# A change to a kernel

A Trainium2 kernel in Tile for eight cores. Each change is traced through the code before it is run; then its result is given, and at the end why.

## The inputs

From the reference program:

~~~python
kernel_name = 'mk_adj_ffn_d1_adj_r2_56a2d4'
~~~

The reference program's inputs, by name, type and shape, before any split over the cores:

~~~text
x: bfloat16 [8, 1024, 128]
adj: bfloat16 [8, 1024, 1024]
nodemask: bfloat16 [8, 1024]
L0_gnn_weight: bfloat16 [5, 128, 128]
L0_gnn_w_ih: bfloat16 [384, 128]
L0_gnn_w_hh: bfloat16 [384, 128]
L0_gnn_b_ih: bfloat16 [384]
L0_gnn_b_hh: bfloat16 [384]
L0_ffn_Wr: bfloat16 [128, 8]
L0_ffn_br: bfloat16 [8]
L0_ffn_W1: bfloat16 [8, 128, 256]
L0_ffn_b1: bfloat16 [8, 256]
L0_ffn_W2: bfloat16 [8, 256, 128]
L0_ffn_b2: bfloat16 [8, 128]
L0_ffn_gamma: bfloat16 [128]
L0_ffn_beta: bfloat16 [128]
~~~

## The kernel

This version passes the check below. Lines that stand in the diff are not repeated here, as marked.

~~~python
import math
from concourse import bass, mybir
from concourse.kernels.custom_comms.operand import get_peer_info
from concourse.libnrt import PhysicalAddress, logical_to_physical_core_id
from concourse.masks import make_identity
ACT = mybir.ActivationFunctionType
ALU = mybir.AluOpType
AX = mybir.AxisListType
ENG = mybir.EngineType
BF = mybir.dt.bfloat16
F32 = mybir.dt.float32
U32 = mybir.dt.uint32
P = 128
N = 1024
NB = 8
NC = 4
CW = 256
E = 8
L = 5
CORES = [list(range(8))]
LN_EPS = 1e-5
EXP_LN_SET = "natural_log_exp_and_others"
def input_shard_spec():
    shard = ("core_a", "core_b", "hbm")
    return {
        "x": (shard, None, None),
        "adj": (shard, None, None),
        "nodemask": (shard, None),
    }
def chip_core(arm, rank):
    logical = arm.logical - arm.logical % 8 + rank
    return PhysicalAddress.from_phys(logical_to_physical_core_id(logical, arm.node_id_4), node_id=arm.node_id_4)
def send(nc, cc, arm, c, every, mine, out_v):
    rank = arm.logical % 8
    if rank:
        to = get_peer_info(arm.pa, chip_core(arm, 0))
        cc.remote_dma(
            every[:, rank, :], mine, remote_sem=cc.sems[c],
            pid=to.peer_pid, routing_id=to.peer_routing_id, dma_engine_mask=to.peer_dma_mask,
        )
        return
    cc.wait_entry_barrier(synchronizes=[every[:]])
    nc.sync.dma_start(out_v[c][:, 0], mine)
    inc = sum(bin(get_peer_info(chip_core(arm, r), arm.pa).peer_dma_mask).count("1") for r in range(1, 8))
    cc.wait_inc(cc.sems[c], inc, acquire=[every[:]])
    nc.sync.dma_start(out_v[c][:, 1:], every[:, 1:])
def kernel(tc, ins, outs):
    nc = tc.nc
    out = outs[0]
    mm = nc.tensor.matmul
    V = nc.vector
    S = nc.scalar
    G = nc.gpsimd
    with (
        tc.sbuf_pool(name="const", bufs=1) as const,
        tc.sbuf_pool(name="work", bufs=2) as work,
        tc.psum_pool(name="psum", bufs=1) as psum,
    ):
        def ps(tag, shape, dt=F32):
            return psum.tile(shape, dt, name="ps" + tag, tag=tag, bufs=2)
        S.preload_act_table_set(EXP_LN_SET)
        load = nc.sync.dma_start
        xs = [const.tile([P, 4, P], BF, name=f"xs{u}") for u in range(2)]
        for u in range(2):
            load(xs[u][:], ins["x"][0].rearrange("(b p) d -> p b d", p=P)[:, 4 * u : 4 * u + 4, :])
        pieces = [(0, 2), (2, 4), (4, 6), (6, 7), (7, 8)]
        adj = [const.tile([P, hi - lo, N], BF, name=f"adj{lo}") for lo, hi in pieces]
        amat = [const.tile([P, hi - lo, N], BF, name=f"amat{lo}") for lo, hi in pieces]
        block = {b: amat[i][:, b - lo, :] for i, (lo, hi) in enumerate(pieces) for b in range(lo, hi)}
        adj_src = ins["adj"][0].rearrange("(b p) j -> p b j", p=P)
        def load_adj(i):
            lo, hi = pieces[i]
            load(adj[i][:], adj_src[:, lo:hi, :])
        wg = [const.tile([P, P], BF, name=f"wg{l}") for l in range(L)]
        wih = const.tile([P, 3, P], BF, name="wih")
        whh = const.tile([P, 3, P], BF, name="whh")
        bias_rows = const.tile([6, P], BF, name="bias_rows")
        load_adj(0)
        load(whh[:], ins["L0_gnn_w_hh"].rearrange("(g c) d -> c g d", c=P))
        load(wih[:], ins["L0_gnn_w_ih"].rearrange("(g c) d -> c g d", c=P))
        load(wg[0][:], ins["L0_gnn_weight"][0])
        load_adj(1)
        load(bias_rows[0:3, :], ins["L0_gnn_b_ih"].rearrange("(g c) -> g c", c=P))
        load(bias_rows[3:6, :], ins["L0_gnn_b_hh"].rearrange("(g c) -> g c", c=P))
        for i in range(2, 5):
            load_adj(i)
        for l in range(1, L):
            load(wg[l][:], ins["L0_gnn_weight"][l])
        rows = const.tile([1, 2 * P + E], BF, name="rows")
        load(rows[:, 0:P], ins["L0_ffn_gamma"][:].unsqueeze(0))
        load(rows[:, P : 2 * P], ins["L0_ffn_beta"][:].unsqueeze(0))
        load(rows[:, 2 * P :], ins["L0_ffn_br"][:].unsqueeze(0))
        wr = const.tile([P, E], BF, name="wr")
# ... lines 94 to 101 stand in the diff
        load(w1[:], ins["L0_ffn_W1"].rearrange("e d f -> d e f"))
        w2 = const.tile([P, E, 2, P], BF, name="w2")
        load(w2[:], ins["L0_ffn_W2"].rearrange("e (g f) d -> f e g d", f=P))
        warm_src = const.tile([P, 512], BF, name="warm_src")
        V.memset(warm_src[:], 0.0)
        ident = const.tile([P, P], BF, name="ident")
        make_identity(nc, ident[:])
        cr = const.tile([P, P + E], BF, name="cr")
        V.tensor_scalar(cr[:, 0:P], ident[:], -1.0 / P, None, op0=ALU.add)
        mean_w = const.tile([P, P], BF, name="mean_w")
        V.memset(mean_w[:], 1.0 / P)
        eps = const.tile([P, 1], F32, name="eps")
        V.memset(eps[:], LN_EPS)
        ones_row = const.tile([1, P], BF, name="ones_row")
        V.memset(ones_row[:], 1.0)
        ones_f = const.tile([P, P], F32, name="ones_f")
# ... lines 118 to 125 stand in the diff
        whhT = const.tile([P, 3, P], BF, name="whhT")
        bias = const.tile([P, 6], F32, name="bias")
        brz = const.tile([P, 2], F32, name="brz")
        b1T = const.tile([P, 2, E], F32, name="b1T")
        gb = const.tile([P, 2 * P], BF, name="gb")
        def warm(n):
            pw = ps("M", [P, 512])
            for i in range(n):
                mm(pw[:], lhsT=warm_src[:, 0:P], rhs=warm_src[:], start=True, stop=True)
        late = []
        def late_weights():
            pb = ps("M", [P, 2, E])
            for g in range(2):
                mm(pb[:, g, :], lhsT=b1r[:, g, :], rhs=ident[0:E, 0:E], start=True, stop=True)
            pc = ps("M", [P, 2 * P + E])
            mm(pc[:, 0 : 2 * P], lhsT=ones_row[:], rhs=rows[:, 0 : 2 * P], start=True, stop=True)
            mm(pc[:, 2 * P :], lhsT=cr[:, 0:P], rhs=wr[:], start=True, stop=True)
            late.extend((pb, pc))
        def late_weights_out():
            pb, pc = late
            V.tensor_copy(b1T[:], pb[:])
            S.copy(gb[:], pc[:, 0 : 2 * P])
            V.tensor_scalar(cr[:, P:], pc[:, 2 * P :], 1.0 / N, None, op0=ALU.mult)
        x1T = [const.tile([P, CW], BF, name=f"x1T{c}") for c in range(NC)]
        hm = [const.tile([P, CW], BF, name=f"hm{c}") for c in range(NC)]
        mcols = [maskT[:, c * CW : (c + 1) * CW] for c in range(NC)]
        def message(l, c, h):
            pm = ps("M", [P, 2, P])
            for k in range(2):
                mm(pm[:, k, :], lhsT=h[c][:, k * P : (k + 1) * P], rhs=wg[l][:], start=True, stop=True)
            ms = work.tile([P, 2, P], BF, name=f"ms{c}")
            return ms, pm
        def message_out(on_dve, ms, pm):
            if on_dve:
                V.tensor_copy(ms[:], pm[:])
            else:
                S.copy(ms[:], pm[:])
        def aggregate(pa, j, c, ms, ks=(0, 1)):
            for k in ks:
                mm(
                    pa[j][:], lhsT=ms[:, k, :], rhs=block[2 * c + k][:, j * 512 : (j + 1) * 512],
                    start=(c == 0 and k == 0), stop=(c == NC - 1 and k == 1),
                )
        def gate_rz(c, h):
            prz = ps("RZ", [P, 2, CW])
            mm(prz[:, 0, :], lhsT=whhT[:, 0, :], rhs=h[c][:], start=True, stop=False, skip_group_check=True)
            mm(prz[:, 1, :], lhsT=whhT[:, 1, :], rhs=h[c][:], start=False, stop=False, skip_group_check=True)
            return prz
        def gate_n(c, h):
            pih = ps("IH", [P, 2, CW])
            mm(pih[:, 1, :], lhsT=whhT[:, 2, :], rhs=h[c][:], start=True, stop=True, skip_group_check=True)
            return pih
        def gate_i(prz, pih, ag):
            mm(prz[:, 0, :], lhsT=wihT[:, 0, :], rhs=ag[:], start=False, stop=False, skip_group_check=True)
            mm(prz[:, 1, :], lhsT=wihT[:, 1, :], rhs=ag[:], start=False, stop=True, skip_group_check=True)
            mm(pih[:, 0, :], lhsT=wihT[:, 2, :], rhs=ag[:], start=False, stop=True, skip_group_check=True)
        def agg_out(pa, c):
# ... lines 183 to 216 stand in the diff
            return v
        def dve3(l, c, v, zh):
# ... lines 219 to 225 stand in the diff
        x1v = [t[:].rearrange("d (p b) -> d b p", b=2) for t in x1T]
        pxn = [None] * NC
        def ln2_center(c):
            pxn[c] = ps("M" if c < 2 else "A", [P, 2, P + E])
            for b in range(2):
                mm(pxn[c][:, b, :], lhsT=x1v[c][:, b, :], rhs=cr[:], start=True, stop=True)
        def ln2_square(c, on_dve):
            if on_dve:
                st = work.tile([P, 2, 6], F32, name="stx")
                for b in range(2):
                    V.bn_stats(st[:, b, :], pxn[c][:, b, 0:P])
                for b in range(2):
                    V.bn_aggr(mvx[:, c, b, :], st[:, b, :])
                return
            for b in range(2):
                junk = work.tile([P, P], BF, name="junk")
                S.activation(
                    junk[:], pxn[c][:, b, 0:P], ACT.Square, scale=P**-0.5, accum_out=mvx[:, c, b, 1:2]
                )
# ... lines 245 to 251 stand in the diff
            V.tensor_scalar(amat[i][:], adj[i][:], 0.0, None, op0=ALU.not_equal)
        warm(5)
        pxc = []
        sq = []
        pvar = []
        rs = []
        def gate_weights(src, dst):
            pt = ps("IH", [P, 3, P], BF)
# ... lines 260 to 312 stand in the diff
        convert(2)
        V.tensor_copy(bias[:], pb[:])
        V.tensor_tensor(brz[:], bias[:, 0:2], bias[:, 3:5], op=ALU.add)
        rz = [None] * NC
        ih = [None] * NC
        for c in range(2):
# ... lines 319 to 325 stand in the diff
        for l in range(L):
# ... lines 327 to 411 stand in the diff
        lnv = work.tile([P, NC * 2], F32, name="lnv")
        S.activation(lnv[:], mvx[:, :, :, 1].rearrange("p c b -> p (c b)"), ACT.Ln, bias=eps[:])
# ... lines 414 to 419 stand in the diff
            rstd[:].rearrange("p c b -> p (c b)").unsqueeze(2).broadcast_to([P, NC * 2, E]), op=ALU.mult,
        )
        part = work.tile([P, E], F32, name="part")
        V.tensor_reduce(part[:], prod[:].rearrange("p s e -> p e s"), axis=AX.X, op=ALU.add)
        pl = ps("RZ", [P, E])
        mm(pl[:], lhsT=ones_row[:], rhs=rows[:, 2 * P :], start=True, stop=False)
        mm(pl[:], lhsT=ones_f[:], rhs=part[:], start=False, stop=True)
# ... lines 427 to 433 stand in the diff
            pn = ps("RZ", [P, 2, CW])
            for i in range(2):
# ... lines 436 to 447 stand in the diff
        sm = work.tile([P, 1], F32, name="sm")
        S.activation(ex[:], pl[:], ACT.Exp, bias=nmx[:], accum_out=sm[:])
        S.preload_act_table(ACT.Gelu)
        ri = work.tile([P, 1], F32, name="ri")
        V.reciprocal(ri[:], sm[:])
        rw = work.tile([P, E], F32, name="rw")
        V.tensor_scalar(rw[:], ex[:], ri[:], None, op0=ALU.mult)
        rwall = work.tile([P, 8, E], F32, name="rwall")
# ... lines 456 to 483 stand in the diff
        tot = work.tile([P, E], F32, name="tot")
        V.tensor_reduce(tot[:], rwall[:].rearrange("p r e -> p e r"), axis=AX.X, op=ALU.add)
        sc = work.tile([P, E], F32, name="sc")
        V.reciprocal(sc[:], tot[:])
        ss = work.tile([P, E], F32, name="ss")
        V.scalar_tensor_tensor(ss[:], sc[:], 1.0 / cap, rwc[:], op0=ALU.min, op1=ALU.mult)
        top = work.tile([P, 8], F32, name="top")
        V.max(top[:], ss[:])
        idx = work.tile([P, 8], U32, name="idx")
# ... lines 493 to 511 stand in the diff
                        p1[:],
                        lhsT=w1[:, bass.ds(e_pe[k], 1), f * P : (f + 1) * P].rearrange("p o f -> p (o f)"),
# ... lines 514 to 623 stand in the diff
~~~

## The check

Each version is built for the chip and then run in the instruction-level simulator with its race detector on. The run must end, and the outputs must be finite and agree with the reference within bounds. A version can fail by a data race, a semaphore race, a deadlock, NaN or inf, wrong values, a read of memory that it has not written, or a refusal by the build. The simulator fills memory that was never written with NaN and refuses most reads of bytes that still belong to an earlier tile. Tile gives a tile its slot at its first write; tiles of one tag take their slots in the order in which the code first writes them, while other ready work may be reordered; a deadlock over slots is found when the kernel is built. The race detector takes semaphore waits and drains, with what follows from them, as order. Queue order serves between TensorE's matmuls and transposes, except in the row-tile case below; on another engine it does not order a compute instruction's write after an earlier compute instruction's read, whatever the distance. It also counts as data races, when nothing orders them, two engines on one PSUM bank and 32-partition quadrant, reads included; two matmuls from different row tiles of one tiling mode into one bank and quadrant; and two Pool instructions in which different Q7 cores both read or both write the same 16 partitions, the cores being counted from each operand's start partition. A wait on an engine's compute instruction covers its earlier compute instructions. Most reads of SBUF or PSUM bytes last written under another tensor's name are refused, padding included.

## Change 1, to the kernel above

~~~diff
--- before.py
+++ after.py
@@ -94,8 +94,8 @@
         load(wr[:], ins["L0_ffn_Wr"][:, :])
         b1r = const.tile([E, 2, P], BF, name="b1r")
         load(b1r[:], ins["L0_ffn_b1"].rearrange("e (g f) -> e g f", f=P))
-        b2r = const.tile([1, E, P], BF, name="b2r")
-        load(b2r[:], ins["L0_ffn_b2"][:, :].unsqueeze(0))
+        b2r = const.tile([E, P], BF, name="b2r")
+        load(b2r[:], ins["L0_ffn_b2"][:, :])
         maskT = const.tile([P, N], BF, name="maskT")
         load(maskT[:], ins["nodemask"][:, :].broadcast_to([P, N]))
         w1 = const.tile([P, E, 2 * P], BF, name="w1")
@@ -118,8 +118,8 @@
         G.memset(ones_f[:], 1.0)
         neghalf = const.tile([P, 2], F32, name="neghalf")
         G.memset(neghalf[:], -0.5)
-        econst = const.tile([P, E], F32, name="econst")
-        G.memset(econst[:], math.e)
+        iota = const.tile([E, 1], F32, name="iota")
+        G.iota(iota[:], pattern=[[0, 1]], base=0, channel_multiplier=1, allow_small_or_imprecise_dtypes=True)
         xT = [const.tile([P, CW], BF, name=f"xT{c}") for c in range(NC)]
         hT = [work.tile([P, CW], BF, name=f"hT{c}") for c in range(NC)]
         wihT = const.tile([P, 3, P], BF, name="wihT")
@@ -183,34 +183,40 @@
             a = work.tile([P, CW], BF, name=f"ag{c}")
             S.copy(a[:], pa[c // 2][:, (c % 2) * CW : (c % 2 + 1) * CW])
             return a
-        def sig(l, c, prz, h):
+        def sig(c, prz):
             r = work.tile([P, CW], BF, name=f"r{c}")
             z = work.tile([P, CW], BF, name=f"z{c}")
             S.activation(r[:], prz[:, 0, :], ACT.Sigmoid, bias=brz[:, 0:1])
             S.activation(z[:], prz[:, 1, :], ACT.Sigmoid, bias=brz[:, 1:2])
+            return r, z
+        def keep(l, c, z, h):
             zh = work.tile([P, CW], BF, name=f"zh{c}")
             G.tensor_tensor(zh[:], z[:], (hm if l == L - 1 else h)[c][:], op=ALU.mult)
-            return r, z, zh
-        def dve1(l, c, r, z, pih):
+            if l == L - 1:
+                zx = work.tile([P, CW], BF, name=f"zx{c}")
+                G.tensor_tensor(zx[:], zh[:], xT[c][:], op=ALU.add)
+                return zx
+            return zh
+        def dve_t(c, pih, r):
             t = work.tile([P, CW], BF, name=f"t{c}")
             V.scalar_tensor_tensor(t[:], pih[:, 1, :], bias[:, 5:6], r[:], op0=ALU.add, op1=ALU.mult)
+            return t
+        def dve_t2(c, pih, t):
+            t2 = work.tile([P, CW], BF, name=f"t2{c}")
+            V.tensor_tensor(t2[:], pih[:, 0, :], t[:], op=ALU.add)
+            return t2
+        def comp(l, c, z):
             zc = work.tile([P, CW], BF, name=f"zc{c}")
             V.tensor_scalar(zc[:], z[:], -1.0, 1.0, op0=ALU.mult, op1=ALU.add)
-            t2 = work.tile([P, CW], BF, name=f"t2{c}")
-            V.tensor_tensor(t2[:], pih[:, 0, :], t[:], op=ALU.add)
             if l == L - 1:
                 zcm = work.tile([P, CW], BF, name=f"zcm{c}")
                 V.tensor_tensor(zcm[:], zc[:], mcols[c], op=ALU.mult)
-                zc = zcm
-            return t2, zc
+                return zcm
+            return zc
         def tanh(c, t2):
             nn = work.tile([P, CW], BF, name=f"nn{c}")
             S.activation(nn[:], t2[:], ACT.Tanh, bias=bias[:, 2:3])
             return nn
-        def residual(c, zh):
-            zx = work.tile([P, CW], BF, name=f"zx{c}")
-            V.tensor_tensor(zx[:], zh[:], xT[c][:], op=ALU.add)
-            return zx
         def dve2(c, zc, nn):
             v = work.tile([P, CW], BF, name=f"v{c}")
             V.tensor_tensor(v[:], zc[:], nn[:], op=ALU.mult)
@@ -219,7 +225,34 @@
             dst = x1T[c] if l == L - 1 else work.tile([P, CW], BF, name=f"hT{c}")
             V.tensor_tensor(dst[:], v[:], zh[:], op=ALU.add)
             return dst
-        xcn = [const.tile([P, 2, P], BF, name=f"xcn{c}") for c in range(NC)]
+        w2c = const.tile([P, E, 2, 2 * P], BF, name="w2c")
+        b2c = const.tile([E, 2 * P], BF, name="b2c")
+        def times_gamma(lo, hi):
+            n = hi - lo
+            V.tensor_tensor(
+                w2c[:, lo:hi, :, P:].rearrange("f e g d -> f (e g) d"),
+                w2c[:, lo:hi, :, 0:P].rearrange("f e g d -> f (e g) d"),
+                gb[:, 0:P].unsqueeze(1).broadcast_to([P, 2 * n, P]), op=ALU.mult,
+            )
+        def experts_centre(l):
+            lo = 2 * l
+            src = w2[:, lo : lo + 2].rearrange("f e g d -> f (e g) d")
+            nm = work.tile([P, 4], F32, name="nm")
+            V.tensor_reduce(nm[:], src, axis=AX.X, op=ALU.add)
+            V.tensor_scalar(nm[:], nm[:], 1.0 / P, None, op0=ALU.mult)
+            V.tensor_tensor(
+                w2c[:, lo : lo + 2, :, 0:P].rearrange("f e g d -> f (e g) d"), src,
+                nm[:].unsqueeze(2).broadcast_to([P, 4, P]), op=ALU.subtract,
+            )
+            if l:
+                times_gamma(lo - 2, lo)
+            if l == 2:
+                nb = work.tile([E, 1], F32, name="nb")
+                V.tensor_reduce(nb[:], b2r[:], axis=AX.X, op=ALU.add)
+                V.tensor_scalar(nb[:], nb[:], -1.0 / P, None, op0=ALU.mult)
+                V.tensor_scalar(b2c[:, 0:P], b2r[:], nb[:], None, op0=ALU.add)
+                V.tensor_tensor(b2c[:, P:], b2c[:, 0:P], gb[0:E, 0:P], op=ALU.mult)
+        xcn = [const.tile([P, 2, 2 * P], BF, name=f"xcn{c}") for c in range(NC)]
         lgt = const.tile([P, NC, 2, E], F32, name="lgt")
         mvx = const.tile([P, NC, 2, 2], F32, name="mvx")
         rstd = const.tile([P, NC, 2], F32, name="rstd")
@@ -245,7 +278,7 @@
         def ln2_logit(c):
             V.tensor_copy(lgt[:, c], pxn[c][:, :, P:])
         def ln2_out(c):
-            S.copy(xcn[c][:], pxn[c][:, :, 0:P])
+            S.copy(xcn[c][:, :, 0:P], pxn[c][:, :, 0:P])
         ordered = tc.manual_schedule(engines={ENG.PE, ENG.Activation, ENG.DVE, ENG.Pool})
         ordered.__enter__()
         def convert(i):
@@ -260,53 +293,62 @@
             for g in range(3):
                 nc.tensor.transpose(pt[:, g, :], src[:, g, :], ident[:])
             V.tensor_copy(dst[:], pt[:])
+        px = []
         for u in range(2):
-            px = ps("IH", [P, 4, P], BF)
+            px.append(ps("IH", [P, 4, P], BF))
             for k in range(4):
-                nc.tensor.transpose(px[:, k, :], xs[u][:, k, :], ident[:])
+                nc.tensor.transpose(px[u][:, k, :], xs[u][:, k, :], ident[:])
+        for u in range(2):
             pc = ps("RZ", [P, 2, CW])
             for i in range(2):
                 c = 2 * u + i
-                V.tensor_copy(xT[c][:], px[:, 2 * i : 2 * i + 2, :].rearrange("p k q -> p (k q)"))
+                V.tensor_copy(xT[c][:], px[u][:, 2 * i : 2 * i + 2, :].rearrange("p k q -> p (k q)"))
                 mm(pc[:, i, :], lhsT=cr[:, 0:P], rhs=xT[c][:], start=True, stop=True)
             pxc.append(pc)
             s = work.tile([P, 2, CW], BF, name="sq")
             S.activation(s[:], pc[:], ACT.Square)
             sq.append(s)
-        convert(0)
-        for u in range(2):
+        lnt = []
+        def x_var(u):
             pv = ps("A", [P, 512])
             mm(pv[:], lhsT=mean_w[:], rhs=sq[u][:].rearrange("p i q -> p (i q)"), start=True, stop=True)
             pvar.append(pv)
-            ln = work.tile([P, 512], F32, name="lnx")
-            S.activation(ln[:], pvar[u][:], ACT.Ln, bias=eps[:])
-            r = work.tile([P, 2, CW], F32, name="rsx")
-            S.activation(r[:].rearrange("p i q -> p (i q)"), ln[:], ACT.Exp, scale=-0.5)
-            rs.append(r)
+        def x_ln(u):
+            lnt.append(work.tile([P, 512], F32, name="lnx"))
+            S.activation(lnt[u][:], pvar[u][:], ACT.Ln, bias=eps[:])
+        def x_exp(u):
+            rs.append(work.tile([P, 2, CW], F32, name="rsx"))
+            S.activation(rs[u][:].rearrange("p i q -> p (i q)"), lnt[u][:], ACT.Exp, scale=-0.5)
+        def normal_x(c):
+            V.tensor_tensor(hT[c][:], pxc[c // 2][:, c % 2, :], rs[c // 2][:, c % 2, :], op=ALU.mult)
+        x_var(0)
+        x_ln(0)
+        x_var(1)
+        convert(0)
+        x_exp(0)
+        x_ln(1)
+        x_exp(1)
         gate_weights(whh, whhT)
         gate_weights(wih, wihT)
         warm(2)
         ms = [None] * NC
         pms = [None] * NC
-        def normal_x(c):
-            V.tensor_tensor(hT[c][:], pxc[c // 2][:, c % 2, :], rs[c // 2][:, c % 2, :], op=ALU.mult)
         normal_x(0)
         normal_x(1)
-        convert(1)
         for c in range(2):
             ms[c], pms[c] = message(0, c, hT)
-            message_out(False, ms[c], pms[c])
+            message_out(True, ms[c], pms[c])
         normal_x(2)
         normal_x(3)
-        warm(1)
+        convert(1)
         pa = [ps("A", [P, 512]) for j in range(2)]
         aggregate(pa, 0, 0, ms[0])
         aggregate(pa, 1, 0, ms[0])
-        aggregate(pa, 0, 1, ms[1])
-        aggregate(pa, 1, 1, ms[1])
         for c in range(2, NC):
             ms[c], pms[c] = message(0, c, hT)
             message_out(False, ms[c], pms[c])
+        aggregate(pa, 0, 1, ms[1])
+        aggregate(pa, 1, 1, ms[1])
         S.preload_act_table(ACT.Sigmoid)
         pb = ps("M", [P, 6])
         mm(pb[:], lhsT=bias_rows[:], rhs=ident[0:6, 0:6], start=True, stop=True)
@@ -319,7 +361,7 @@
             rz[c] = gate_rz(c, hT)
             ih[c] = gate_n(c, hT)
         aggregate(pa, 0, 2, ms[2])
-        aggregate(pa, 1, 2, ms[2])
+        aggregate(pa, 1, 2, ms[2], ks=(0,))
         convert(3)
         convert(4)
         aggregate(pa, 0, 3, ms[3])
@@ -327,85 +369,107 @@
             last = l == L - 1
             ag = [agg_out(pa, 0), agg_out(pa, 1), None, None]
             new = [None] * NC
+            aggregate_tail = lambda: (aggregate(pa, 1, 2, ms[2], ks=(1,)), aggregate(pa, 1, 3, ms[3]))
             gate_i(rz[0], ih[0], ag[0])
             gate_i(rz[1], ih[1], ag[1])
-            aggregate(pa, 1, 3, ms[3])
-            s0 = sig(l, 0, rz[0], hT)
-            t2_0, zc0 = dve1(l, 0, s0[0], s0[1], ih[0])
-            s1 = sig(l, 1, rz[1], hT)
-            if l == 2:
+            aggregate_tail()
+            rz[2] = None
+            r0, z0 = sig(0, rz[0])
+            t0 = dve_t(0, ih[0], r0)
+            t20 = dve_t2(0, ih[0], t0)
+            r1, z1 = sig(1, rz[1])
+            t1 = dve_t(1, ih[1], r1)
+            zh0 = keep(l, 0, z0, hT)
+            zh1 = keep(l, 1, z1, hT)
+            zc0 = comp(l, 0, z0)
+            nn0 = tanh(0, t20)
+            t21 = dve_t2(1, ih[1], t1)
+            zc1 = comp(l, 1, z1)
+            ag[2] = agg_out(pa, 2)
+            ag[3] = agg_out(pa, 3)
+            nn1 = tanh(1, t21)
+            if l == 1:
                 late_weights_out()
             rz[2] = gate_rz(2, hT)
             rz[3] = gate_rz(3, hT)
-            nn0 = tanh(0, t2_0)
-            t2_1, zc1 = dve1(l, 1, s1[0], s1[1], ih[1])
-            ag[2] = agg_out(pa, 2)
-            ag[3] = agg_out(pa, 3)
-            zh0 = residual(0, s0[2]) if last else s0[2]
+            ih[2] = gate_n(2, hT)
+            gate_i(rz[2], ih[2], ag[2])
             v0 = dve2(0, zc0, nn0)
             new[0] = dve3(l, 0, v0, zh0)
-            nn1 = tanh(1, t2_1)
-            ih[2] = gate_n(2, hT)
-            gate_i(rz[2], ih[2], ag[2])
-            ih[3] = gate_n(3, hT)
-            s2 = sig(l, 2, rz[2], hT)
-            zh1 = residual(1, s1[2]) if last else s1[2]
-            v1 = dve2(1, zc1, nn1)
             nms = [None] * NC
             if not last:
-                nms[0], pm = message(l + 1, 0, new)
-                message_out(True, nms[0], pm)
+                nms[0], pm0 = message(l + 1, 0, new)
+            ih[3] = gate_n(3, hT)
             gate_i(rz[3], ih[3], ag[3])
+            v1 = dve2(1, zc1, nn1)
+            if not last:
+                message_out(True, nms[0], pm0)
             new[1] = dve3(l, 1, v1, zh1)
-            if last:
-                ln2_center(0)
-                ln2_center(1)
-            t2_2, zc2 = dve1(l, 2, s2[0], s2[1], ih[2])
-            s3 = sig(l, 3, rz[3], hT)
+            r2, z2 = sig(2, rz[2])
+            r3, z3 = sig(3, rz[3])
+            zh2 = keep(l, 2, z2, hT)
+            zh3 = keep(l, 3, z3, hT)
             if l == L - 2:
                 for c in range(2):
                     G.tensor_tensor(hm[c][:], new[c][:], mcols[c], op=ALU.mult)
             if not last:
+                nrz = [gate_rz(0, new), None, None, None]
+                nih = [None] * NC
+                nms[1], pm1 = message(l + 1, 1, new)
+                message_out(False, nms[1], pm1)
                 npa = [ps("A", [P, 512]) for j in range(2)]
                 aggregate(npa, 0, 0, nms[0])
-                nms[1], pm = message(l + 1, 1, new)
-                message_out(False, nms[1], pm)
                 aggregate(npa, 1, 0, nms[0])
                 aggregate(npa, 0, 1, nms[1])
                 aggregate(npa, 1, 1, nms[1])
-            nn2 = tanh(2, t2_2)
-            t2_3, zc3 = dve1(l, 3, s3[0], s3[1], ih[3])
-            zh2 = residual(2, s2[2]) if last else s2[2]
+            else:
+                ln2_center(0)
+                ln2_center(1)
+                ln2_square(0, False)
+            t2 = dve_t(2, ih[2], r2)
+            t22 = dve_t2(2, ih[2], t2)
+            t3 = dve_t(3, ih[3], r3)
+            zc2 = comp(l, 2, z2)
+            nn2 = tanh(2, t22)
+            t23 = dve_t2(3, ih[3], t3)
+            zc3 = comp(l, 3, z3)
+            nn3 = tanh(3, t23)
+            if not last:
+                nrz[1] = gate_rz(1, new)
+                nih[0] = gate_n(0, new)
             v2 = dve2(2, zc2, nn2)
             new[2] = dve3(l, 2, v2, zh2)
-            if last:
-                ln2_square(0, False)
-            nn3 = tanh(3, t2_3)
-            if not last:
-                nrz = [gate_rz(0, new), None, None, None]
-                nih = [gate_n(0, new), None, None, None]
-                nms[2], pm = message(l + 1, 2, new)
-                message_out(False, nms[2], pm)
-                nrz[1] = gate_rz(1, new)
-                nih[1] = gate_n(1, new)
-            zh3 = residual(3, s3[2]) if last else s3[2]
             v3 = dve2(3, zc3, nn3)
             new[3] = dve3(l, 3, v3, zh3)
             if l == L - 2:
                 for c in range(2, NC):
                     G.tensor_tensor(hm[c][:], new[c][:], mcols[c], op=ALU.mult)
             if not last:
-                nms[3], pm = message(l + 1, 3, new)
-                message_out(False, nms[3], pm)
+                nms[2], pm2 = message(l + 1, 2, new)
+                message_out(False, nms[2], pm2)
+                nih[1] = gate_n(1, new)
+                nms[3], pm3 = message(l + 1, 3, new)
+                message_out(False, nms[3], pm3)
                 aggregate(npa, 0, 2, nms[2])
                 aggregate(npa, 0, 3, nms[3])
-                if l == 1:
+                if l == 0:
                     late_weights()
-                aggregate(npa, 1, 2, nms[2])
+                aggregate(npa, 1, 2, nms[2], ks=(0,))
                 hT, ms, pa, rz, ih = new, nms, npa, nrz, nih
+                experts_centre(l)
         S.preload_act_table_set(EXP_LN_SET)
         ln2_center(2)
         ln2_center(3)
+        x1b = [const.tile([P, 4, P], BF, name=f"x1b{q}") for q in range(2)]
+        px1 = []
+        for q in range(2):
+            px = ps("IH", [P, 4, P], BF)
+            for i in range(2):
+                for b in range(2):
+                    nc.tensor.transpose(px[:, 2 * i + b, :], x1v[2 * q + i][:, b, :], ident[:])
+            px1.append(px)
+        def x1_natural(q):
+            V.tensor_tensor(x1b[q][:], px1[q][:], gb[:, P:].unsqueeze(1).broadcast_to([P, 4, P]), op=ALU.add)
         ln2_square(2, True)
         ln2_square(3, True)
         ln2_square(1, False)
@@ -414,6 +478,7 @@
         S.activation(rstd[:].rearrange("p c b -> p (c b)"), lnv[:], ACT.Exp, scale=-0.5)
         for c in range(NC):
             ln2_logit(c)
+        x1_natural(0)
         prod = work.tile([P, NC * 2, E], F32, name="prod")
         V.tensor_tensor(
             prod[:], lgt[:].rearrange("p c b e -> p (c b) e"),
@@ -427,7 +492,7 @@
         dg = [const.tile([P, 2, P], BF, name=f"dg{c}") for c in range(NC)]
         xn2T = [const.tile([P, 2, CW], BF, name=f"xn2T{q}") for q in range(2)]
         def diagonal(c):
-            eng = V if c < 2 else G
+            eng = G if c == 3 else V
             for b in range(2):
                 eng.tensor_scalar(dg[c][:, b, :], ident[:], rstd[:, c, b : b + 1], None, op0=ALU.mult)
         def normal(q):
@@ -436,12 +501,19 @@
                 for b in range(2):
                     c = 2 * q + i
                     mm(
-                        pn[:, i, b * P : (b + 1) * P], lhsT=xcn[c][:, b, :], rhs=dg[c][:, b, :],
+                        pn[:, i, b * P : (b + 1) * P], lhsT=xcn[c][:, b, 0:P], rhs=dg[c][:, b, :],
                         start=True, stop=True,
                     )
-            return pn
+            S.copy(xn2T[q][:], pn[:])
+        def xcn_gamma(c):
+            V.tensor_tensor(
+                xcn[c][:, :, P:], xcn[c][:, :, 0:P], gb[:, 0:P].unsqueeze(1).broadcast_to([P, 2, P]), op=ALU.mult
+            )
         for c in range(NC):
             ln2_out(c)
+        diagonal(3)
+        x1_natural(1)
+        diagonal(0)
         nmx = work.tile([P, 1], F32, name="nmx")
         V.tensor_reduce(nmx[:], pl[:], axis=AX.X, op=ALU.max, negate=True)
         ex = work.tile([P, E], F32, name="ex")
@@ -456,28 +528,16 @@
         with tc.collective(replica_groups=CORES, shared_outs=[rwall[:]], sems=1) as cc:
             inc = cc.remote_dma_broadcast_einops(rwall[:], rw[:], remote_sem=cc.sems[0], repeat="R p f -> S p R f")
             cc.wait_inc(cc.sems[0], inc, acquire=[rwall[:]])
-        diagonal(0)
-        diagonal(1)
-        warm(2)
-        pn0 = normal(0)
         cap = float(math.ceil(8 * N * 1.25 / E)) / N
         rwc = work.tile([P, E], F32, name="rwc")
+        diagonal(1)
         V.tensor_scalar(rwc[:], rw[:], cap, None, op0=ALU.mult)
-        V.tensor_copy(xn2T[0][:], pn0[:])
         diagonal(2)
-        diagonal(3)
-        pn1 = normal(1)
-        x1b = [const.tile([P, 4, P], BF, name=f"x1b{q}") for q in range(2)]
-        px1 = []
-        for q in range(2):
-            px = ps("M", [P, 4, P], BF)
-            for i in range(2):
-                for b in range(2):
-                    nc.tensor.transpose(px[:, 2 * i + b, :], x1v[2 * q + i][:, b, :], ident[:])
-            px1.append(px)
-        pw = ps("A", [P, 512])
-        for i in range(4):
-            mm(pw[:], lhsT=warm_src[:, 0:P], rhs=warm_src[:], start=True, stop=True)
+        xcn_gamma(0)
+        warm(2)
+        normal(0)
+        warm(3)
+        normal(1)
         every = [const.tile([P, 8, CW], BF, name=f"every{c}") for c in range(NC)]
         sends = tc.collective(replica_groups=CORES, shared_outs=[t[:] for t in every], sems=NC)
         cs = sends.__enter__()
@@ -493,19 +553,36 @@
         V.max_index(idx[:], top[:], ss[:])
         sh = work.tile([P, E], F32, name="sh")
         V.tensor_scalar(sh[:], top[:], top[:, 0:1], None, op0=ALU.subtract)
+        th = work.tile([P, E], F32, name="th")
+        S.activation(th[:], sh[:], ACT.Tanh, scale=0.5)
+        def expert(engine, k):
+            return nc.values_load(
+                idx[0:1, k : k + 1], engines=[engine], min_val=0, max_val=E - 1,
+                skip_runtime_bounds_check_because="max_index of a row of 8 values is within 0..7",
+            )
+        e_pe = [expert(ENG.PE, 0), None]
+        e_ac = [expert(ENG.Activation, k) for k in range(2)]
+        e_dv = [expert(ENG.DVE, k) for k in range(2)]
+        idf = work.tile([E, 2], F32, name="idf")
+        V.tensor_copy(idf[:], idx[0:E, 0:2])
+        hot = work.tile([E, 2], F32, name="hot")
+        V.tensor_tensor(hot[:], idf[:], iota[:].broadcast_to([E, 2]), op=ALU.is_equal)
+        dn = work.tile([P, E], F32, name="dn")
+        V.tensor_scalar(dn[:], th[:], -1.0, 1.0, op0=ALU.mult, op1=ALU.add)
+        V.reciprocal(dn[:], dn[:])
         ex2 = work.tile([P, E], F32, name="ex2")
-        G.tensor_tensor(ex2[:], econst[:], sh[:], op=ALU.pow)
-        V.tensor_copy(xn2T[1][:], pn1[:])
-        e_dv = [V.value_load(idx[0:1, k : k + 1], min_val=0, max_val=E - 1) for k in range(2)]
+        sm2 = work.tile([P, 1], F32, name="sm2")
+        V.scalar_tensor_tensor(ex2[:], th[:], 1.0, dn[:], op0=ALU.add, op1=ALU.mult, accum_out=sm2[:])
+        ri2 = work.tile([P, 1], F32, name="ri2")
+        V.reciprocal(ri2[:], sm2[:])
+        df = work.tile([P, 1], F32, name="df")
+        V.tensor_scalar(df[:], ex2[:, 0:1], ex2[:, 1:2], ri2[:], op0=ALU.subtract, op1=ALU.mult)
         hid = [const.tile([P, 4, 512], BF, name=f"hid{q}") for q in range(2)]
-        e_pe = []
-        e_ac = []
         pf = [[], []]
         for q in range(2):
             for k in range(2):
-                if q == 0:
-                    e_pe.append(nc.tensor.value_load(idx[0:1, k : k + 1], min_val=0, max_val=E - 1))
-                    e_ac.append(S.value_load(idx[0:1, k : k + 1], min_val=0, max_val=E - 1))
+                if e_pe[k] is None:
+                    e_pe[k] = expert(ENG.PE, k)
                 for f in range(2):
                     p1 = ps("RZ" if f == 0 else "IH", [P, 512])
                     mm(
@@ -514,110 +591,86 @@
                         rhs=xn2T[q][:].rearrange("p i q -> p (i q)"), start=True, stop=True,
                     )
                     pf[q].append(p1)
-        def gelu(q, n, lo, hi):
+        def gelu(c, n):
+            q, lo = c // 2, (c % 2) * CW
             k, f = n // 2, n % 2
             S.activation(
-                hid[q][:, n, lo:hi], pf[q][n][:, lo:hi], ACT.Gelu,
+                hid[q][:, n, lo : lo + CW], pf[q][n][:, lo : lo + CW], ACT.Gelu,
                 bias=b1T[:, f, bass.ds(e_ac[k], 1)],
             )
-        for n in range(4):
-            gelu(0, n, 0, 512)
-        for i in range(2):
+        t2w = work.tile([P, 1], F32, name="t2w")
+        gelu(0, 0)
+        S.activation(t2w[:], df[:], ACT.Tanh, scale=0.5)
+        for n in range(1, 4):
+            gelu(0, n)
+        for c in range(1, NC):
             for n in range(4):
-                gelu(1, n, i * CW, (i + 1) * CW)
-        def x1_natural(q):
-            V.tensor_tensor(x1b[q][:], px1[q][:], gb[:, P:].unsqueeze(1).broadcast_to([P, 4, P]), op=ALU.add)
-        x1_natural(0)
-        sm2 = work.tile([P, 1], F32, name="sm2")
-        V.tensor_reduce(sm2[:], ex2[:], axis=AX.X, op=ALU.add)
-        ri2 = work.tile([P, 1], F32, name="ri2")
-        V.reciprocal(ri2[:], sm2[:])
-        df = work.tile([P, 1], F32, name="df")
-        V.tensor_scalar(df[:], ex2[:, 1:2], ex2[:, 0:1], ri2[:], op0=ALU.subtract, op1=ALU.mult)
-        ed = work.tile([P, 1], F32, name="ed")
-        G.tensor_tensor(ed[:], econst[:, 0:1], df[:], op=ALU.pow)
-        x1_natural(1)
-        dn = work.tile([P, 1], F32, name="dn")
-        V.tensor_scalar(dn[:], ed[:], 1.0, None, op0=ALU.add)
+                gelu(c, n)
+        xcn_gamma(1)
         tw = work.tile([P, 2], F32, name="tw")
-        V.reciprocal(tw[:, 0:1], dn[:])
-        V.tensor_tensor(tw[:, 1:2], tw[:, 0:1], ed[:], op=ALU.mult)
+        V.tensor_scalar(tw[:, 0:1], t2w[:], 0.5, 0.5, op0=ALU.mult, op1=ALU.add)
+        V.tensor_scalar(tw[:, 1:2], t2w[:], -0.5, 0.5, op0=ALU.mult, op1=ALU.add)
         w2s = []
         for k in range(2):
-            wk = work.tile([P, 2, P], BF, name=f"w2s{k}")
+            wk = work.tile([P, 2, 2 * P], BF, name=f"w2s{k}")
             V.tensor_scalar(
-                wk[:].unsqueeze(1), w2[:, bass.ds(e_dv[k], 1), :, :], tw[:, k : k + 1], None, op0=ALU.mult
+                wk[:].unsqueeze(1), w2c[:, bass.ds(e_dv[k], 1), :, :], tw[:, k : k + 1], None, op0=ALU.mult
             )
             w2s.append(wk)
-        b2a = work.tile([1, P], F32, name="b2a")
-        V.tensor_scalar(b2a[:].unsqueeze(1), b2r[:, bass.ds(e_dv[0], 1), :], tw[0:1, 0:1], None, op0=ALU.mult)
-        b2w = work.tile([1, P], BF, name="b2w")
-        V.scalar_tensor_tensor(
-            b2w[:].unsqueeze(1), b2r[:, bass.ds(e_dv[1], 1), :], tw[0:1, 1:2], b2a[:].unsqueeze(1),
-            op0=ALU.mult, op1=ALU.add,
-        )
-        py = [None, None]
-        def y_start(q):
-            py[q] = ps("A", [P, 4, P])
-            for i in range(2):
+        wc = work.tile([E, 2], F32, name="wc")
+        V.tensor_tensor(wc[:], hot[:], tw[0:E, :], op=ALU.mult)
+        wcol = work.tile([E, 1], BF, name="wcol")
+        V.tensor_tensor(wcol[:], wc[:, 0:1], wc[:, 1:2], op=ALU.add)
+        py = [None] * NC
+        def second(c):
+            q, lo = c // 2, (c % 2) * CW
+            py[c] = ps("A" if c < 2 else "M", [P, 2, 2 * P])
+            for b in range(2):
+                mm(
+                    py[c][:, b, :], lhsT=dg[c][:, b, :], rhs=xcn[c][:, b, :],
+                    start=(b == 0), stop=False, skip_group_check=True,
+                )
+            for b in range(2):
+                mm(
+                    py[c][:, b, :], lhsT=wcol[:].broadcast_to([E, P]), rhs=b2c[:],
+                    start=False, stop=False, skip_group_check=True,
+                )
+            for n in range(4):
                 for b in range(2):
                     mm(
-                        py[q][:, 2 * i + b, :], lhsT=dg[2 * q + i][:, b, :], rhs=xcn[2 * q + i][:, b, :],
-                        start=(i == 0 and b == 0), stop=False, skip_group_check=True,
+                        py[c][:, b, :], lhsT=hid[q][:, n, lo + b * P : lo + (b + 1) * P],
+                        rhs=w2s[n // 2][:, n % 2, :], start=False, stop=(n == 3), skip_group_check=True,
                     )
-            for s in range(4):
-                mm(py[q][:, s, :], lhsT=ones_row[:], rhs=b2w[:], start=False, stop=False, skip_group_check=True)
-        def y_add(q, n, slots):
-            for s in slots:
-                mm(
-                    py[q][:, s, :], lhsT=hid[q][:, n, s * P : (s + 1) * P], rhs=w2s[n // 2][:, n % 2, :],
-                    start=False, stop=(n == 3), skip_group_check=True,
-                )
         out_v = out.rearrange("r (c p b) d -> c p r (b d)", c=NC, b=2)
-        st3 = [None] * NC
+        r3 = [None] * NC
         def ln3_stats(c):
-            q, i = c // 2, c % 2
             st = work.tile([P, 2, 6], F32, name="st")
             mv = work.tile([P, 2, 2], F32, name="mv")
             for b in range(2):
-                V.bn_stats(st[:, b, :], py[q][:, 2 * i + b, :])
+                V.bn_stats(st[:, b, :], py[c][:, b, 0:P])
             for b in range(2):
                 V.bn_aggr(mv[:, b, :], st[:, b, :])
+            r3[c] = work.tile([P, 2], F32, name="r3")
             ve = work.tile([P, 2], F32, name="ve")
             V.tensor_scalar(ve[:], mv[:, :, 1], LN_EPS, None, op0=ALU.add)
-            r3 = work.tile([P, 2], F32, name="r3")
-            G.tensor_tensor(r3[:], ve[:], neghalf[:], op=ALU.pow)
-            yg = work.tile([P, 2, P], BF, name="yg")
-            for b in range(2):
-                V.scalar_tensor_tensor(
-                    yg[:, b, :], py[q][:, 2 * i + b, :], mv[:, b, 0:1], gb[:, 0:P],
-                    op0=ALU.subtract, op1=ALU.mult,
-                )
-            st3[c] = r3, yg
+            G.tensor_tensor(r3[c][:], ve[:], neghalf[:], op=ALU.pow)
         def ln3_out(c):
             q, i = c // 2, c % 2
-            r3, yg = st3[c]
             fin = work.tile([P, 2, P], BF, name=f"fin{c}")
             for b in range(2):
                 V.scalar_tensor_tensor(
-                    fin[:, b, :], yg[:, b, :], r3[:, b : b + 1], x1b[q][:, 2 * i + b, :],
+                    fin[:, b, :], py[c][:, b, P:], r3[c][:, b : b + 1], x1b[q][:, 2 * i + b, :],
                     op0=ALU.mult, op1=ALU.add,
                 )
             flat = fin[:].rearrange("p b d -> p (b d)")
             for arm in tc.SwitchCoreId([ENG.Pool, ENG.SP]):
                 send(nc, cs, arm, c, every[c], flat, out_v)
-        y_start(0)
-        for n in range(4):
-            y_add(0, n, range(4))
-        y_start(1)
-        for n in range(4):
-            y_add(1, n, range(2))
-        for n in range(4):
-            y_add(1, n, range(2, 4))
-        ln3_stats(0)
         for c in range(NC):
-            if c + 1 < NC:
-                ln3_stats(c + 1)
+            second(c)
+        xcn_gamma(2)
+        xcn_gamma(3)
+        for c in range(NC):
+            ln3_stats(c)
             ln3_out(c)
         sends.__exit__(None, None, None)
         ordered.__exit__(None, None, None)
~~~

### Trace

1. The hunks, in order.
- Setup: `b2r` becomes `[E, P]`; `econst` goes and `iota` `[E, 1]` comes, written by Pool.
- Layer helpers: `sig`/`dve1`/`residual` split into `sig`, `keep`, `dve_t`, `dve_t2`, `comp`; `zx` moves to Pool.
- New `w2c` `[P, E, 2, 2P]` and `b2c` `[E, 2P]`, with `times_gamma` and `experts_centre`; `xcn[c]` widens to `[P, 2, 2P]`, and `ln2_out` fills only the half `0:P`.
- Prologue reordered (tags IH, RZ, A, M).
- Layer loop reordered; `late_weights` at l=0, `late_weights_out` at l=1, `experts_centre(l)` inside `if not last`; `px1` moves to IH.
- Tail: `xcn_gamma`, `normal` copying on ScalarE, softmax by Tanh, `hot`, `gelu` per chunk, `second(c)` into `py[c]` (tags A and M), `ln3_out` reading `py[c][:, b, P:]`.

2. `b2r` and `iota`. The load writes 8 partitions of `[E, P]`, and `experts_centre(2)` reads them as `b2r[:]` with `nb[:]`, 8 rows and one scalar each. `iota` is written by `G.iota` with `channel_multiplier=1` and read as `iota[:].broadcast_to([E, 2])`. Each partition holds its own index, as the comparison with `idf` needs. Closed by those writers.

3. Prologue slots. Does holding two `px` tiles block tag IH? Both have their transposes issued first, and VectorE copies `px[0]` and `px[1]` before `gate_weights` needs IH again. Both `pc` in RZ are released by `normal_x(0..3)`, ahead of `gate_rz`. Tag A holds the two `pv`, released by `x_ln(0)` and `x_ln(1)` before `pa`. For M, message 2 needs the slot of message 0, whose `message_out(True, ...)` precedes `normal_x(2)` on VectorE. `aggregate(pa, 0, 1, ...)` needs `convert(1)`, placed before it and depending on no later TensorE work. No cycle there.

4. Layer loop, l=0. `gate_rz(2)` needs the RZ slot of `rz[0]`, released by `r0, z0`; these need only `gate_i(rz[0], ...)`, earlier on TensorE. `gate_n(2)` needs the slot of `ih[0]`, released by `t20`. `gate_rz(0, new)` needs `r2, z2`, and `gate_n(0, new)` needs `t22`; their producers `gate_i(rz[2], ...)` come first. `npa` needs both `pa` released, done by the four `agg_out`. The delayed half of block (1,2) is issued by `aggregate_tail`, called while `pa` and `ms` still name the old layer, so all eight K blocks are accumulated once with `stop` at c=3, k=1. No slot cycle in the middle layers either.

5. `late_weights` at l=0 fills both M slots with `pb` and `pc`. The next M use is `message(l + 1, 0, new)` at l=1. `late_weights_out()` at l=1 stands before it on VectorE and ScalarE and needs no later TensorE instruction. Closed.

6. Last layer. `keep` reads `hm[c]`, written on Pool at l=3. `ln2_center(0)` and `(1)` take M after the message copies, and `(2)`, `(3)` take A after `agg_out`. `px1` takes IH after `t22` and `t23`. These close by earlier reads.

7. Is every expert of `w2c` finished? The calls run for l=0..3, since `experts_centre(l)` is under `if not last`. Trips: l=0 centres experts 0,1 and skips gamma; l=1 centres 2,3 and runs `times_gamma(0, 2)`; l=2 centres 4,5 and runs `times_gamma(2, 4)`; l=3 centres 6,7 and runs `times_gamma(4, 6)`. The function is new and its only call is `times_gamma(lo - 2, lo)`. `w2c[:, 6:8, :, P:]` therefore has no writer. It is read by `w2c[:, bass.ds(e_dv[k], 1), :, :]` when the router picks 6 or 7. That is a fault depending on data.

8. Does the gamma source exist in time? `gb` is written by `S.copy(gb[:], ...)` at l=1, before `times_gamma(0, 2)` at that trip's end. `b2c` is written in both halves at l=2. Closed.

9. Router arithmetic. `th = tanh(sh/2)`, so `(1 + th)/(1 - th)` is `exp(sh)`, and `sh <= 0` keeps `dn` at 1 or more. `tw[:, 0:1] = 0.5 + 0.5*tanh(df/2)` is the sigmoid of `ex2[0] - ex2[1]` normalised, the two-way softmax. `hot` times `tw` summed gives the column selecting rows of `b2c`. Values hold.

10. `second(c)` in one bank: `[P, 2, 2P]` fp32 is 512 words, 2 KiB. `start=(b == 0)` clears the bits of the whole bank, and b=1 with `start=False` overwrites clear columns. The Trainium skill's PSUM page states that clearing extends over the whole 2 KiB bank. Later matmuls accumulate. The bank use is sound.

11. The operand of that first matmul is `rhs=xcn[c][:, b, :]`, all 256 columns. Columns `0:P` come from `ln2_out(c)`. Columns `P:` come from `xcn_gamma(c)` alone. Where are its four calls? `xcn_gamma(0)` stands before `warm(2)`; `xcn_gamma(1)` after the `gelu` loop, before `tw`. Both precede `second`. The other two read:
`for c in range(NC): second(c)`, then `xcn_gamma(2)`, `xcn_gamma(3)`.
So `second(2)` reads `xcn[2][:, b, P:]` before any line has written it, and `second(3)` likewise.

12. Could scheduling repair that? Dependencies follow the order of the code, so the earlier read and later write give a write-after-read: VectorE waits for TensorE. The manual order covers PE and DVE as well. Nothing makes the read wait for the write. `xcn` is in the `const` pool with `bufs=1`, one name per c, so the tile has its slot from `ln2_out` and its second half is simply never written: NaN by the simulator's fill.

13. Does the NaN reach an output? For c=2, `py[2][:, b, P:]` gets NaN through `dg[2]`, and accumulation keeps it. `ln3_out(2)` reads `py[c][:, b, P:]` into `fin`, which is sent. `bn_stats` reads `0:P` only, and `xcn_gamma(0)` and `(1)` precede `second`, so chunks 0 and 1 are untouched by this fault, but chunks 2 and 3 are NaN on every core and for any data.

14. Remaining places. `p1` tags: RZ is freed by the `S.copy` in `normal`, IH by `x1_natural(0)` and `(1)`, and q=1 waits on `gelu(0, n)` and `gelu(1, n)`, which precede on ScalarE. `py[0..1]` take A after `ln2_out`, `py[2..3]` take M after the warm tiles. `wcol[:].broadcast_to([E, P])` is a step of 0 in the free dimension, with partitions from dim 0. No refusal or hang is visible.

15. Ranking: step 11 is certain on every schedule and every input; step 7 depends on the chosen experts. Although the root is a read of unwritten bytes, the bytes belong to no earlier tile, so it should appear as NaN in the matmul of `second(2)` (or earlier in `w2s` if expert 6 or 7 is picked). The forecast is failure by NaN.

Verdict before the run: it produces NaN or inf (chance of passing: 3 in 100).

### Result

The version read memory that it had not written, or went out of bounds.

~~~text
concourse.bass_interp.WorkerFailure: Worker process crashed during simulation: 1 (exit code 1), 3 (exit code 1), 4 (exit code 1), 5 (exit code 1), 6 (exit code 1), 7 (exit code 1)
Worker 1 raised RuntimeError: Attempt to read data for sbuf tensor w2c_199 (id: 64) accessed memory that's partially uninitialized
(The other workers' errors are in this exception's `raised`, and on stderr.)
~~~

## Trying a fix

Step 7 found it: `w2c_199` is `w2c`, and its gamma half for experts 6 and 7 has no writer when a crashed worker scales the chosen expert. Centring at l=3 must be followed by `times_gamma(6, 8)`. Step 11's `xcn_gamma(2)` and `(3)` must precede `second`.

~~~diff
--- before.py
+++ after.py
@@ -247,4 +247,6 @@
             if l:
                 times_gamma(lo - 2, lo)
+            if l == L - 2:
+                times_gamma(lo, lo + 2)
             if l == 2:
                 nb = work.tile([E, 1], F32, name="nb")
@@ -666,8 +668,8 @@
             for arm in tc.SwitchCoreId([ENG.Pool, ENG.SP]):
                 send(nc, cs, arm, c, every[c], flat, out_v)
+        xcn_gamma(2)
+        xcn_gamma(3)
         for c in range(NC):
             second(c)
-        xcn_gamma(2)
-        xcn_gamma(3)
         for c in range(NC):
             ln3_stats(c)
~~~

The added call completes all eight experts, and both halves of every `xcn[c]` are now written before the matmuls read them. The moved VectorE operations need only `xcn` and `gb`, so they add no wait on later TensorE work, and no tile or slot is added. What remains is a fault in the tail that the crash hid, such as a race or a value outside the bounds; that keeps the chance well below certain. Chance of passing: 80 in 100.

The patched version passed the check.

The run confirms that the patched version passes; it was not run on a chip. The patch cures the fault: experts 6 and 7 get their gamma half, and both late `xcn_gamma` calls now come before `second`. The two hunks were not run apart, so that the moved calls were needed rests on the code. The moved calls give up their place behind the `second` matmuls: `second(2)` and `second(3)` now wait for them.

## Why change 1 failed

The rule is the check's own: a read of memory that was never written can fail a version, and here it fails even where half of the read bytes are written. Before the change, `w2` was loaded whole and scaled directly, and `xcn[c]` had one half, which `ln2_out(c)` filled, so no full-width read could meet a half without a writer.

The second fault, in `xcn`, falls under the same rule together with code order: a read placed before the write gets no wait for it. On worker 1 `w2c` is met first, since `second(0)`, ahead on TensorE, needs `w2s`.

A chip would be harmed: by the code, whatever those SBUF bytes held would go into the output, for `w2c` whenever expert 6 or 7 is picked and for `xcn` with any data (not run).

The trace in hindsight. The forecast missed the kind of failure, though step 7 found the unwritten columns of the tensor that the message names. Step 7 decides it: "`w2c[:, 6:8, :, P:]` therefore has no writer".

Step 15 is false: "it should appear as NaN in the matmul of `second(2)`". The simulator raised an error on the partially uninitialized read, and worker 1 named `w2c`, read before `second(2)`. Step 12's "NaN by the simulator's fill" leans on the same belief that such a read passes silently, and its "simply never written" is loose: `xcn_gamma(2)` does write that half, but after the read. Step 13's "chunks 2 and 3 are NaN on every core" is an outcome that worker 1 did not reach. Step 15 ranked the `xcn` fault first, with `w2s` only in a bracket.

The `xcn` fault of step 11 follows from the code. The shown message does not report it, and the patched version lacks it. How workers 2 and 8 would have ended stays open.

To carry over. When a loop fills one half of a buffer an iteration late, write out the ranges of every trip and check that the last one is finished, in the last trip or after the loop, before it is read. In a buffer widened to two halves, check that each half's writer stands before the first full-width read.
